# A change to a kernel

A Trainium2 kernel in Tile. Each change is traced through the code before it is run; then its result is given, and at the end why.

## The inputs

From the reference program:

~~~python
kernel_name = 'mk_xattn_ffn_d4_seqx_r8_a8e6a6'
~~~

The reference program's inputs, by name, type and shape:

~~~text
x: float32 [4, 512, 128]
ctx_1024: float32 [4, 77, 128]
mask_1xSxS2_ff0: float32 [1, 512, 77]
mask_BxSxS2_bk0: bool [4, 512, 77]
L0_xattn_fm_w: float32 [8, 8]
L0_xattn_fm_b: float32 [8]
L0_xattn_fc_w: float32 [128, 256]
L0_xattn_fc_b: float32 [128]
L0_ffn_Wg: float32 [128, 8]
L0_ffn_Ws1: float32 [128, 256]
L0_ffn_Ws3: float32 [128, 256]
L0_ffn_Ws2: float32 [256, 128]
L0_ffn_We1: float32 [8, 128, 256]
L0_ffn_We3: float32 [8, 128, 256]
L0_ffn_We2: float32 [8, 256, 128]
L1_xattn_Wq: float32 [128, 128]
L1_xattn_bq: float32 [128]
L1_xattn_Wk: float32 [128, 128]
L1_xattn_bk: float32 [128]
L1_xattn_Wv: float32 [128, 128]
L1_xattn_bv: float32 [128]
L1_xattn_Wo: float32 [128, 128]
L1_xattn_bo: float32 [128]
L1_ffn_gate_w: float32 [8, 128]
L1_ffn_gate_b: float32 [8]
L1_ffn_w1: float32 [8, 128, 512]
L1_ffn_b1: float32 [8, 512]
L1_ffn_w2: float32 [8, 512, 128]
L1_ffn_b2: float32 [8, 128]
L2_xattn_kernel_q: float32 [1, 1, 128, 128]
L2_xattn_kernel_k: float32 [1, 1, 128, 128]
L2_xattn_kernel_v: float32 [1, 1, 128, 128]
L2_xattn_bias_q: float32 [128]
L2_xattn_bias_k: float32 [128]
L2_xattn_bias_v: float32 [128]
L2_ffn_W1: float32 [512, 128]
L2_ffn_b1: float32 [512]
L2_ffn_W2: float32 [128, 512]
L2_ffn_b2: float32 [128]
L2_ffn_scale: float32 []
L3_xattn_Wq: float32 [128, 128]
L3_xattn_Wkv: float32 [128, 256]
L3_xattn_Wproj: float32 [128, 128]
L3_xattn_bproj: float32 [128]
L3_ffn_ln1_g: float32 [128]
L3_ffn_ln1_b: float32 [128]
L3_ffn_ln2_g: float32 [128]
L3_ffn_ln2_b: float32 [128]
L3_ffn_wq: float32 [128, 128]
L3_ffn_bq: float32 [128]
L3_ffn_wk: float32 [128, 128]
L3_ffn_bk: float32 [128]
L3_ffn_wv: float32 [128, 128]
L3_ffn_bv: float32 [128]
L3_ffn_wo: float32 [128, 128]
L3_ffn_bo: float32 [128]
L3_ffn_gate_w: float32 [128, 8]
L3_ffn_gate_b: float32 [8]
L3_ffn_w1: float32 [8, 128, 512]
L3_ffn_b1: float32 [8, 512]
L3_ffn_w2: float32 [8, 512, 128]
L3_ffn_b2: float32 [8, 128]
~~~

## The kernel

This version passes the check below. Parts that the changes do not touch are left out, as marked.

~~~python
import math
from contextlib import ExitStack
import concourse.bass as bass
import concourse.tile as tile
from concourse import mybir
from concourse._compat import with_exitstack
F32 = mybir.dt.float32
BF16 = mybir.dt.bfloat16
U8 = mybir.dt.uint8
I32 = mybir.dt.int32
AF = mybir.ActivationFunctionType
ALU = mybir.AluOpType
AX = mybir.AxisListType
B, S, D, NK, H = 4, 512, 128, 77, 16
NK1 = NK + 1
NT = S // 128
NG = 4
E = 8
CAP = max(1, math.ceil(1.25 * (B * S / E)))
EPS = 1e-5
TS = 256
# ... lines 22 to 24 left out
def _layout(names):
    at, offs = 0, {}
# ... lines 27 to 30 left out
PACKS = {
    "pc": [("m4", 4), ("m2", 2), ("t77", 6), ("t78", 6)],
    "pi": [("i77", 4 * NK), ("i78", 4 * NK1), ("i128", 512), ("sel", 4 * NK1), ("id", 128)],
    "p0": [("ident", 128), ("upper", 128), ("shift", 32), ("rev", 8), ("bd", 256), ("fc", 256),
           ("sgn", 1), ("fb", 1)],
    "p1": [("wg", 8), ("ws1", 256), ("ws3", 256), ("ws2", 256)],
    "p2": [("wq", 128), ("wk", 128), ("wv", 128), ("wo", 128), ("qb", 1), ("kb", 1)],
    "p3": [("wg", 8), ("w1", 4096), ("w2", 4096), ("b1", 32), ("b2", 8)],
    "p4": [("wq", 128), ("wk", 128), ("wv", 128), ("bq", 1), ("bk", 1), ("mask", 512)],
    "p5": [("w1", 512), ("w2", 512), ("b1", 4), ("scale", 1)],
    "p6": [("wq", 128), ("wk", 128), ("wv", 128), ("wo", 128)],
# ... lines 42 to 52 stand in the diff
def tile_kernel(ctx: ExitStack, tc: tile.TileContext, ins, out):
    nc = tc.nc
    wp = ctx.enter_context(tc.tile_pool(name="weights", bufs=1))
    res = ctx.enter_context(tc.tile_pool(name="residual", bufs=1))
    base = ctx.enter_context(tc.tile_pool(name="base", bufs=2))
    small = ctx.enter_context(tc.tile_pool(name="small", bufs=4))
    psc = ctx.enter_context(tc.tile_pool(name="psc", bufs=2, space=bass.MemoryType.PSUM))
    pmm = ctx.enter_context(tc.tile_pool(name="pmm", bufs=1, space=bass.MemoryType.PSUM))
    def load_pack(name, pool, tag):
        w = pool.tile([128, LAYOUTS[name][1]], F32, tag=tag, name=name)
        nc.sync.dma_start(out=w, in_=ins[name])
        offs = LAYOUTS[name][0]
        return lambda n: w[:, offs[n][0] : offs[n][1]]
    ctx_tok = wp.tile([NK, B, D], F32, tag="ctx_tok", name="ctx_tok")
    nc.sync.dma_start(out=ctx_tok, in_=ins["ctx"].rearrange("b k d -> k b d"))
    p0 = load_pack("p0", wp, "p0")
    cst = load_pack("pc", wp, "pc")
    xs = []
    for b in range(B):
        xb = res.tile([128, NT, D], F32, tag=f"x{b}", name=f"x{b}")
        nc.scalar.dma_start(out=xb, in_=ins["x"][b].rearrange("(i p) d -> p i d", p=128))
# ... lines 74 to 79 stand in the diff
    pr = load_pack("pr", wp, "pr")
    p4 = load_pack("p4", wp, "p4")
    p5 = load_pack("p5", wp, "p5")
    p6 = load_pack("p6", wp, "p6")
    p7 = load_pack("p7", wp, "p7")
    def row(n):
        return rows_t[0:1, ROW_LAYOUT[0][n][0] : ROW_LAYOUT[0][n][1]]
    ident = p0("ident")
    rev = p0("rev")
    ones = wp.tile([128, 128], F32, tag="ones", name="ones")
# ... lines 90 to 93 left out
    with tc.tile_pool(name="tmp", bufs=1) as tp:
# ... lines 95 to 104 left out
    onesb = wp.tile([128, 128], BF16, tag="onesb", name="onesb")
    nc.vector.memset(onesb, 1.0)
    route = ctx.enter_context(tc.tile_pool(name="route", bufs=1))
# ... lines 108 to 127 left out
    keep = early.enter_context(tc.tile_pool(name="keep", bufs=1))
    p3 = load_pack("p3", keep, "p3")
    m3s = []
    for i in range(2):
        m = wp.tile([128, NT, 128], BF16, tag=f"m3_{i}", name=f"m3_{i}")
        nc.gpsimd.memset(m, 0.0)
        m3s.append(m)
    banks = [0, 1, 2, 3]
    def mm_tile(k=None):
        if k is None:
            k = banks.pop(0)
            banks.append(k)
# ... lines 140 to 145 stand in the diff
        for i in range(NT):
            nc.vector.bn_stats(stats[:, i, :], xb[:, i, :])
        for i in range(NT):
            nc.vector.bn_aggr(mv[:, i, :], stats[:, i, :])
        std = small.tile([128, NT], F32, tag="std", name="std")
        nc.gpsimd.tensor_scalar(std, mv[:, :, 1], EPS, None, ALU.add)
        rstd = small.tile([128, NT], F32, tag="rstd", name="rstd")
        nc.gpsimd.tensor_tensor(rstd, std, power.to_broadcast([128, NT]), ALU.pow)
        if xhat is None:
# ... lines 155 to 160 left out
    def transposed(xhat, g=None, be=None, pool=None):
        ps = mm_tile()
        for i in range(NT):
            nc.tensor.transpose(ps[:, i * 128 : (i + 1) * 128], xhat[:, i, :], ident)
        if pool is None:
            hT = base.tile([128, S], F32, tag="hT", name="hT", bufs=3)
        else:
            hT = pool.tile([128, S], F32, tag="hT0", name="hT0", bufs=B)
# ... lines 169 to 176 left out
    for nk in (NK, NK1):
        ctx3[nk] = wp.tile([128, B, 3, nk], F32, tag=f"ctx3_{nk}", name=f"ctx3_{nk}")
        nc.gpsimd.memset(ctx3[nk], 0.0)
    for b in range(B):
        ps = mm_tile()
        nc.tensor.transpose(ps[:, :NK], ctx_tok[:, b, :], ident[:NK, :NK])
        nc.vector.tensor_copy(ctxT[:, b, :NK], ps[:, :NK])
        for nk in (NK, NK1):
            nc.gpsimd.tensor_copy(
                ctx3[nk][:, b, :, :NK], ctxT[:, b, None, :NK].to_broadcast([128, 3, NK])
            )
    def values3(pool, nk, wv, bias):
        a = (3 * nk + 1) // 2
        out = []
        for c, (off, n) in enumerate(((0, a), (a, 3 * nk - a), (0, nk))):
            vv = pool.tile([128, B * NG, 32], F32, tag=f"vv{c}", name=f"vv{c}", bufs=1)
            nc.gpsimd.memset(vv, 0.0)
            ps = mm_tile()
# ... lines 195 to 203 stand in the diff
                vh = vv[:, :, :27].rearrange("p x (r w) -> p x r w", w=9)
                nc.vector.tensor_tensor(
                    vh[:n, :, :, 0:8], pv[:n, :, 0:3, :],
                    tm[:, None, :, None].to_broadcast([n, B * NG, 3, 8]), ALU.mult,
                )
                nc.vector.tensor_copy(vh[:n, :, :, 8], tm[:, None, :].to_broadcast([n, B * NG, 3]))
            else:
                nc.vector.tensor_copy(vv[:n, :, 0:8], pv[:n, :, 3, :])
                nc.gpsimd.memset(vv[:n, :, 8:9], 1.0)
            out.append(vv)
        return out
    def head_keys(kbd, src, bias, mask, nh):
        for r in range(nh):
            o = kbd(r)
            if bias is None:
                if r % 2 == 0:
                    nc.scalar.mul(o, src, mask[:, r : r + 1])
                else:
                    nc.vector.tensor_scalar(o, src, mask[:, r : r + 1], None, ALU.mult)
            elif r % 2 == 0:
                nc.scalar.activation(o, src, AF.Identity, scale=mask[:, r : r + 1], bias=bias[:, r : r + 1])
            else:
                nc.vector.tensor_scalar(
                    o, src, mask[:, r : r + 1], bias[:, r : r + 1], ALU.mult, ALU.add
                )
    GAP = 2
    class Unit:
        def __init__(self, pool, b, slots, dv, scale, prepare, shape, finish, late=None):
            self.pool, self.b, self.slots, self.dv, self.scale = pool, b, slots, dv, scale
            self.prepare, self.shape, self.finish, self.late = prepare, shape, finish, late
            self.two = dv == 16
            self.mk, self.p, self.takes = None, {}, []
        def start(self):
# ... lines 237 to 243 stand in the diff
                    nc.tensor.matmul(sc[:, cols], lhsT=lhs, rhs=rhs, start=True, stop=self.mk is None)
            n = self.shape.width
            for g, sc in zip(pair, tiles):
                if self.mk is not None:
                    nc.tensor.matmul(
# ... lines 249 to 255 stand in the diff
            m4 = m3.rearrange("p q (g c) -> p q g c", g=NG)
            nc.vector.tensor_copy(m4[:, :, :, 0:4], mx)
            nc.vector.tensor_tensor(mx, mx, m4[:, :, :, 0:4], ALU.subtract)
            nc.vector.tensor_copy(m4[:, :, :, 4:8], mx)
            nc.vector.tensor_tensor(m4[:, :, :, 8:12], mx, m4[:, :, :, 4:8], ALU.subtract)
            yield GAP
            pm = mm_tile()
# ... lines 263 to 268 left out
        def scores_t(self, i, k):
            sc = sc_tile()
            n = self.shape.rows(i)
            for g in (2 * k, 2 * k + 1):
                lhs, rhs = self.shape.scores_t(self, i, g)
                nc.tensor.matmul(sc[:n, g % 2, :], lhsT=lhs, rhs=rhs, start=True, stop=False)
            return sc
        def exponentials(self, i, k, sc):
            n = self.shape.rows(i)
            cols = self.shape.owners(i)
# ... lines 279 to 292 left out
        def values(self, i, half):
# ... lines 294 to 299 left out
            cols = slice(0, S) if first else slice(half * 256, half * 256 + 256)
# ... lines 301 to 306 left out
            if done:
                if not self.takes:
                    self.o_tok = self.pool.tile([128, NT, H * self.dv], F32, tag="o_tok", name="o_tok")
# ... lines 310 to 314 left out
        def take(self, r0):
# ... lines 316 to 330 left out
            pv = po.rearrange("p (x c) -> p x c", c=32)[:, :, : nh * w]
            pv = pv.rearrange("p x (r e) -> p x r e", e=w)
# ... lines 333 to 350 left out
    side, waits = [], {}
# ... lines 352 to 354 left out
    def side_step(gen):
        try:
            waits[gen] = next(gen) or GAP
        except StopIteration:
            side.remove(gen)
    def side_drain(gen):
        while gen in side:
            side_step(gen)
    def turn():
        for gen in side:
            waits[gen] -= 1
        for gen in list(side):
            if waits[gen] <= 0:
                side_step(gen)
                return
# ... lines 370 to 376 stand in the diff
                starts[u] = units[u].start()
                side_add(starts[u])
        def score_slot(n, pair):
            if n >= len(seq):
                return
            u, i = seq[n]
            if i == 0 and pair[0] == 2:
# ... lines 384 to 390 stand in the diff
                u, i = seq[m]
                if i == units[u].shape.score_steps - 1:
                    readies[u] = units[u].ready()
                    side_add(readies[u], 1, front=True)
            for u in range(len(units)):
                begun = u == 0 or seq.index((u - 1, 0)) <= m
                if begun and (u < 3 or ends[u - 3] - 1 <= n):
# ... lines 398 to 403 stand in the diff
                    u, i = seq[n]
                    if i == 0:
                        side_drain(readies[u])
                    if i < units[u].shape.steps:
                        un = units[u]
                if 0 < n:
                    v, j = seq[n - 1]
                    if j < units[v].shape.steps:
                        old = units[v]
# ... lines 413 to 417 left out
                for k in range(2):
                    if un is not None:
                        sc = un.scores_t(i, k)
# ... lines 421 to 423 left out
                    if un is not None:
                        un.exponentials(i, k, sc)
                    if old is not None and old.values(j, k):
                        side_add(old.tail())
                        w = v + 2
                        if w < len(units) and units[w].late is not None:
                            lates[w] = units[w].late(units[w])
                            side_add(lates[w])
                    turn()
# ... lines 433 to 440 stand in the diff
            for i in range(NT):
                nc.tensor.transpose(
                    ps[:, i * 128 : (i + 1) * 128], o_tok[:, i, c * 128 : (c + 1) * 128], ident
                )
            nc.scalar.copy(aT[:, c, :], ps)
            yield
        ps = mm_tile()
        for i in range(NT):
# ... lines 449 to 457 stand in the diff
    class Cross:
        def __init__(self, nk, dv, kbd, vv, masks=None):
            self.nk, self.kbd, self.vv, self.masks = nk, kbd, vv, masks
            self.two = dv == 16
            self.qpt = 2 if self.two else 1
            self.hw = 4 // self.qpt * nk
            self.width = 4 * nk
            a = (3 * nk + 1) // 2
            if self.two:
                self.chunks = [(r * nk, nk, True, True, r) for r in range(4)]
            else:
                self.chunks = [
                    (0, a, True, False, 0), (a, 3 * nk - a, False, True, 0), (3 * nk, nk, True, True, 3)
                ]
            self.steps, self.score_steps = len(self.chunks), NT
            self.ind = ind[nk]
        def scores(self, un, i, g, t):
            r = slice(32 * g, 32 * g + 32)
            cols = slice(t * self.hw, (t + 1) * self.hw)
# ... lines 477 to 483 stand in the diff
            return self.chunks[i][1]
        def owners(self, i):
            off, n = self.chunks[i][:2]
            return slice(off, off + n)
        def scores_t(self, un, i, g):
# ... lines 489 to 491 left out
            r = slice(32 * g, 32 * g + 32)
# ... lines 493 to 495 left out
        def values(self, un, i, g):
            return self.vv(un.b, i, g)
    class Own:
        width, masks, steps, score_steps, qpt = S, None, 16, 16, 1
        def __init__(self):
            self.ind = ind[128]
        def scores(self, un, i, g, t):
            rs = slice(32 * g, 32 * g + 32)
            qc, r = i // 4, i % 4
# ... lines 505 to 511 stand in the diff
        def owners(self, i):
            return slice(i // 4 * 128, (i // 4 + 1) * 128)
        def scores_t(self, un, i, g):
            rs = slice(32 * g, 32 * g + 32)
            r, kc = i // 4, i % 4
            return un.kbd[rs, r, kc * 128 : (kc + 1) * 128], un.q[rs, :]
# ... lines 518 to 528 left out
        nc.vector.tensor_reduce(m, v, axis=AX.X, op=ALU.max)
# ... lines 530 to 533 left out
        nc.vector.tensor_reduce(m2, eq, axis=AX.X, op=ALU.max)
# ... lines 535 to 538 left out
    def after_all(i, others):
        for o in others:
            tc.add_manual_dep(i.ins, o.ins.name, DATA, reason="rows written one by one")
# ... lines 542 to 546 left out
    class Router:
# ... lines 548 to 597 left out
        def tiles(self, n):
# ... lines 599 to 620 left out
            at = route.tile([128, n], F32, tag="at", name="at")
# ... lines 622 to 633 left out
            nc.vector.tensor_tensor(le, cur, wide(v, n), ALU.mult)
            nc.vector.tensor_reduce(at, le, axis=AX.X, op=ALU.add)
            nc.vector.scalar_tensor_tensor(at, tl, -float(TS), at, ALU.mult, ALU.add)
            far = route.tile([128, n, 2], F32, tag="far", name=f"far_{self.k}")
            nc.vector.tensor_tensor(
                far, at[:, :, None].to_broadcast([128, n, 2]), wide(pr("sl"), n, 2), ALU.is_le
            )
            nc.vector.tensor_scalar(far, far, FAR, None, ALU.mult)
# ... lines 642 to 654 stand in the diff
        at = nc.sync.value_load(tab[0:1, 0, t : t + 1], min_val=0, max_val=xbuf.shape[0] - TS)
        src = xbuf[bass.ds(at, TS), :].rearrange("(p two) d -> p (two d)", two=2)
        after_all(nc.sync.dma_start(out=xt, in_=src), sent)
        wt = pool.tile([128, wcols], F32, tag="wt", name="wt", bufs=4)
        e = nc.sync.value_load(tab[0:1, 1, t : t + 1], min_val=0, max_val=(E - 1) * 128)
        nc.sync.dma_start(out=wt, in_=w[bass.ds(e, 128), :])
# ... lines 661 to 672 left out
    def route0(b):
        xr = base.tile([128, NT, 130], F32, tag="xr", name="xr")
        layernorm(xs[b], xr[:, :, :D])
        yield LN_GAP
        hT = transposed(xr[:, :, :D], pool=keep)
        hT0.append(hT)
# ... lines 679 to 685 stand in the diff
        oh1 = small.tile([128, NT, E], F32, tag="oh1", name="oh1", bufs=2)
        oh2 = small.tile([128, NT, E], F32, tag="oh2", name="oh2", bufs=2)
        m1 = first_max(oh1, gate, NT)
        gate2 = small.tile([128, NT, E], F32, tag="gate2", name="gate2", bufs=2)
        nc.vector.scalar_tensor_tensor(gate2, oh1, -4.0, gate, ALU.mult, ALU.add)
        m2 = first_max(oh2, gate2, NT)
        den = small.tile([128, NT], F32, tag="den", name="den")
        nc.vector.tensor_tensor(den, m1, m2, ALU.add)
# ... lines 694 to 697 left out
        at = small.tile([128, NT, E], F32, tag="at0", name="at0", bufs=2)
        places = yield from router0.count(b, both)
        nc.vector.tensor_tensor(at, places, wide(pr("reg"), NT), ALU.add)
        for k, (oh, m) in enumerate(((oh1, m1), (oh2, m2))):
            if k == 0:
                rows = xr
            else:
                rows = base.tile([128, NT, 130], F32, tag="xr2", name="xr2")
# ... lines 706 to 711 left out
            to = small.tile([128, NT], I32, tag="to", name="to")
            nc.vector.tensor_scalar(to, slot, -1.0, None, ALU.add)
            router0.send(rows, to)
    with tc.tile_pool(name="att0", bufs=2) as ap:
# ... lines 716 to 718 left out
        vb = row("vb0")
# ... lines 720 to 723 left out
        kbd0 = ap.tile([128, 2, B, 2, NK], F32, tag="kbd", name="kbd", bufs=1)
# ... lines 725 to 734 left out
        vv0 = ap.tile([NK, B, H, 32], F32, tag="vv", name="vv", bufs=1)
        nc.gpsimd.memset(vv0, 0.0)
        nc.gpsimd.memset(vv0[:, :, :, 16:17], 1.0)
        for b in range(B):
            ps = mm_tile()
            nc.tensor.matmul(ps[:NK, :256], lhsT=ctxT[:, b, :NK], rhs=bd, start=True, stop=False)
            nc.tensor.matmul(ps[:NK, :256], lhsT=ones[0:1, :NK], rhs=vb, start=False, stop=True)
            nc.scalar.activation(
                vv0[:, b, :, 0:16], ps[:NK, :256].rearrange("p (h e) -> p h e", e=16), AF.Exp
# ... lines 744 to 749 stand in the diff
            un.q = []
            for t in range(2):
                ps = mm_tile()
                nc.tensor.matmul(ps, lhsT=bd[:, t * 128 : (t + 1) * 128], rhs=hT, start=True, stop=True)
                q = ap.tile([128, S], F32, tag=f"q{t}", name=f"q{t}", bufs=3)
                nc.scalar.activation(q, ps, AF.Exp, bias=fb)
# ... lines 756 to 762 stand in the diff
            lambda b, c, g: vv0[:, b, 8 * (c // 2) + 2 * g + c % 2, :],
        )
        attend(
            [Unit(ap, b, NT, 16, 1.0 / math.sqrt(128.0), features, shape, finish0) for b in range(B)], 5, 4
        )
    with tc.tile_pool(name="moe0", bufs=2) as mpool:
        tab, far = router0.tiles(N0)
        def gated(hT, w1, w3, n):
            hid = mpool.tile([128, 2, n], F32, tag=f"hid{n}", name="hid")
            for c in range(2):
                cs = slice(c * 128, (c + 1) * 128)
                sc = sc_tile()
# ... lines 775 to 780 left out
        def shared(b):
            hid = gated(hT0[b], p1("ws1"), p1("ws3"), S)
            py = mm_tile()
            for i in range(NT):
                ts = slice(i * 128, (i + 1) * 128)
# ... lines 786 to 796 left out
        def layer1(t):
# ... lines 798 to 801 left out
            hT = mpool.tile([128, TS], F32, tag="hTt", name="hTt")
# ... lines 803 to 808 left out
        def layer2(t):
            hid, w, idx, wgt = first.pop(t)
            py = mm_tile()
# ... lines 812 to 827 left out
        for b in range(B):
            for k in range(2):
                yb = mpool.tile([128, NT, D], F32, tag="yb", name="yb", bufs=4)
                r0 = k * B * S + b * S
                after_all(
# ... lines 833 to 839 stand in the diff
        kbd = ap.tile([128, B, 4, nk], F32, tag="kbd", name="kbd", bufs=1)
        kbm = None
        if kb is not None:
            kbm = ap.tile([128, 4], F32, tag="kbm", name="kbm", bufs=1)
            nc.vector.tensor_scalar(kbm, cst("m4"), kb, None, ALU.mult)
        head_keys(lambda r: kbd[:, :, r, :], psv, kbm, cst("m4"), 4)
        vv = values3(ap, nk, pk("wv"), bv)
        ns = [(3 * nk + 1) // 2, 3 * nk // 2, nk]
        def prepare(un):
# ... lines 849 to 854 stand in the diff
            ps = mm_tile()
            nc.tensor.matmul(ps, lhsT=pk("wq"), rhs=hT, start=True, stop=True)
            q = ap.tile([128, S], F32, tag="q", name="q", bufs=3)
            if qb is None:
                nc.scalar.copy(q, ps)
            else:
                nc.scalar.activation(q, ps, AF.Identity, bias=qb)
            un.q = [q]
            yield
        shape = Cross(
            nk, 8, lambda b, t: kbd[:, b].rearrange("p r k -> p (r k)"),
            lambda b, c, g: vv[c][: ns[c], b * NG + g, :], masks,
        )
        attend([Unit(ap, b, NT, 8, 1.0 / math.sqrt(8.0), prepare, shape, finish) for b in range(B)], 5, 4)
    router1 = Router(1, xbuf1)
    kept1 = []
    def route1(b):
        xr = base.tile([128, NT, 258], F32, tag="xw", name="xw")
        layernorm(xs[b], xr[:, :, :D])
        nc.gpsimd.tensor_copy(xr[:, :, D : 2 * D], xs[b])
        kept1.append(nc.sync.dma_start(out=ybuf1[b * S : (b + 1) * S].rearrange("(i p) d -> p i d", p=128), in_=xs[b]))
        yield LN_GAP
# ... lines 877 to 883 stand in the diff
        nc.vector.tensor_tensor(lg, lg, lmax[:, :, None].to_broadcast([128, NT, E]), ALU.subtract)
        nc.scalar.activation(lg, lg, AF.Exp)
        top = small.tile([128, NT], F32, tag="top", name="top")
        nc.vector.tensor_reduce(top, lg, axis=AX.X, op=ALU.add)
        nc.vector.reciprocal(xr[:, :, 256], top)
        nc.vector.tensor_copy(xr[:, :, 257], pr("id")[:, b * NT : (b + 1) * NT])
        places = yield from router1.count(b, oh)
        pos = router1.pick(places, oh, "pos")
        first = router1.pick(wide(pr("cap"), NT), oh, "first")
        far = small.tile([128, NT], F32, tag="far1", name="far1")
        nc.vector.tensor_scalar(far, pos, CAP + 0.5, FAR, ALU.is_gt, ALU.mult)
        nc.vector.tensor_tensor(far, far, pos, ALU.add)
        to = small.tile([128, NT], I32, tag="to", name="to")
# ... lines 897 to 908 stand in the diff
        for cp in range(2):
            sc = sc_tile()
            for cc in range(2):
                c = cp + 2 * cc
                nc.tensor.matmul(
                    sc[:, cc, :n], lhsT=w1[:, c * 128 : (c + 1) * 128], rhs=hT, start=True, stop=True
# ... lines 915 to 919 left out
    def relu_layer2(pool, hid, w2, b2, n):
        py = mm_tile()
# ... lines 922 to 928 left out
    with tc.tile_pool(name="moe1", bufs=2) as mpool:
# ... lines 930 to 938 left out
        def layer1(e):
# ... lines 940 to 951 left out
            hT = mpool.tile([128, CAP], F32, tag="hTe", name="hTe")
# ... lines 953 to 957 left out
        def layer2(e):
            xe, idx, hid = held.pop(e)
            yT = relu_layer2(mpool, hid, p3("w2")[:, e * 512 :], p3("b2")[:, e : e + 1], CAP)
            pt = mm_tile()
            for i, (o, n) in enumerate(cuts):
                nc.tensor.transpose(pt[:n, i * D : (i + 1) * D], yT[:, o : o + n], ident)
            ye = mpool.tile([128, 3, D], F32, tag="ye", name="ye", bufs=3)
            for i, (o, n) in enumerate(cuts):
                nc.vector.scalar_tensor_tensor(
                    ye[:n, i, :], pt[:n, i * D : (i + 1) * D], xe[:n, i, 256:257], xe[:n, i, D : 2 * D],
# ... lines 968 to 973 stand in the diff
            if e:
                layer2(e - 1)
        for b in range(B):
            after_all(
                nc.sync.dma_start(out=xs[b], in_=ybuf1[b * S : (b + 1) * S].rearrange("(i p) d -> p i d", p=128)),
# ... lines 979 to 982 left out
    with tc.tile_pool(name="att2", bufs=2) as ap:
        kp = ap.tile([128, B, NK], F32, tag="kp2", name="kp2", bufs=1)
        ps = mm_tile()
        psv = ps[:, : B * NK].rearrange("p (b k) -> p b k", k=NK)
        nc.tensor.matmul(psv, lhsT=p4("wk"), rhs=ctxT[:, :, :NK], start=True, stop=True)
        nc.scalar.activation(kp, psv, AF.Relu, bias=p4("bk"))
# ... lines 989 to 991 left out
            nc.tensor.matmul(ps[:NK, :D], lhsT=ctxT[:, b, :NK], rhs=p4("wv"), start=True, stop=False)
            nc.tensor.matmul(ps[:NK, :D], lhsT=ones[0:1, :NK], rhs=row("bv2"), start=False, stop=True)
            nc.scalar.activation(vp[:, b, :], ps[:NK, :D], AF.Relu)
        for b in range(B):
            hT = transposed(layernorm(xs[b]))
# ... lines 997 to 1002 left out
            lt = ap.tile([NK, S], F32, tag="lt2", name="lt2")
            nc.scalar.activation(lt, ps[:NK, :], AF.Relu, scale=1.0 / math.sqrt(128.0))
            nc.vector.tensor_tensor(lt, lt, p4("mask")[:NK, :], ALU.add)
            ps = mm_tile()
            for i in range(NT):
                ts = slice(i * 128, (i + 1) * 128)
                nc.tensor.matmul(ps[:, ts], lhsT=lt[:, ts], rhs=vp[:, b, :], start=True, stop=True)
            xf = xs[b].rearrange("p i d -> p (i d)")
            nc.vector.scalar_tensor_tensor(xf, ps, 0.0, xf, ALU.max, ALU.add)
# ... lines 1012 to 1017 stand in the diff
            nc.tensor.matmul(ps[:32, :D], lhsT=p0("shift")[0:32, :], rhs=tok, start=True, stop=True)
            sh = fp.tile([32, D], F32, tag="sh", name="sh")
            nc.vector.tensor_scalar_mul(sh, ps[:32, :D], p5("scale")[0:32, :])
            c1 = fp.tile([32, 4, D], F32, tag="c1", name="c1")
            nc.vector.tensor_tensor(
                c1,
                sh[:, None, :].to_broadcast([32, 4, D]),
                ident[0:32, 2:10:2][:, :, None].to_broadcast([32, 4, D]),
# ... lines 1026 to 1043 left out
            for cp in range(2):
                sc = sc_tile()
                for cc in range(2):
                    c = 2 * cp + cc
                    nc.tensor.matmul(
                        sc[:, cc, :], lhsT=w1e[:, c * 128 : (c + 1) * 128], rhs=hT, start=True, stop=True
                    )
                for cc in range(2):
                    c = 2 * cp + cc
                    nc.scalar.activation(hid[:, c, :], sc[:, cc, :], AF.Gelu, bias=p5("b1")[:, c : c + 1])
            py = mm_tile()
            for i in range(NT):
                ts = slice(i * 128, (i + 1) * 128)
# ... lines 1057 to 1065 stand in the diff
        def mask_of(b):
            mtu = ap.tile([NK1, S], U8, tag="mtu", name="mtu")
            nc.sync.dma_start(out=mtu, in_=ins["mask_t"][b])
            mT = ap.tile([NK1, S], BF16, tag="mT", name="mT")
            nc.gpsimd.tensor_copy(mT, mtu)
# ... lines 1071 to 1078 stand in the diff
    def route3(b):
        y = ys[b]
        xr = base.tile([128, NT, 257], F32, tag="xw", name="xw")
        layernorm(y, xr[:, :, :D])
        nc.gpsimd.tensor_tensor(xr[:, :, D : 2 * D], xs[b], y, ALU.add)
        yield LN_GAP
# ... lines 1085 to 1091 stand in the diff
        nc.vector.tensor_copy(xr[:, :, 256], pr("id")[:, b * NT : (b + 1) * NT])
        at = small.tile([128, NT, E], F32, tag="at0", name="at0", bufs=2)
        places = yield from router3.count(b, oh)
        nc.vector.tensor_tensor(at, places, wide(pr("reg"), NT), ALU.add)
        slot = router3.pick(at, oh, "slot")
        to = small.tile([128, NT], I32, tag="to", name="to")
        nc.vector.tensor_scalar(to, slot, -1.0, None, ALU.add)
        router3.send(xr, to)
    ys = {}
    with tc.tile_pool(name="att4", bufs=2) as ap:
        vvs = []
        for i in range(2):
            vv = ap.tile([128, NT, 4, NG, 32], F32, tag=f"vv{i}", name=f"vv{i}", bufs=1)
            nc.gpsimd.memset(vv, 0.0)
            for r in range(4):
# ... lines 1107 to 1114 stand in the diff
            xhat = layernorm(xs[b])
            y = ys[b] = res.tile([128, NT, D], F32, tag=f"y{b}", name=f"y{b}")
# ... lines 1117 to 1122 stand in the diff
            ps = mm_tile()
            nc.tensor.matmul(ps, lhsT=p7("wq"), rhs=un.hT, start=True, stop=True)
            un.q = ap.tile([128, S], F32, tag="q", name="q", bufs=3)
            nc.scalar.activation(un.q, ps, AF.Identity, bias=p7("qb"))
# ... lines 1127 to 1149 stand in the diff
        tab, far = router3.tiles(N3)
        out_rows = out.rearrange("b s d -> (b s) d")
        given = []
        held = {}
        def layer1(t):
            xt, w = tile_rows(mpool, tab, xbuf3, ins["w3"], t, 257, 1029, router3.sent)
            ps = mm_tile()
            for i in range(2):
                nc.tensor.transpose(ps[:, i * 128 : (i + 1) * 128], xt[:, i, :D], ident)
            hT = mpool.tile([128, TS], F32, tag="hTt", name="hTt")
# ... lines 1160 to 1163 left out
        def layer2(t):
            xt, w, idx, hid = held.pop(t)
            yT = relu_layer2(mpool, hid, w[:, 512:1024], w[:, 1028:1029], TS)
            pt = mm_tile()
            for i in range(2):
                nc.tensor.transpose(pt[:, i * 128 : (i + 1) * 128], yT[:, i * 128 : (i + 1) * 128], ident)
            ye = mpool.tile([128, 2, D], F32, tag="ye", name="ye", bufs=3)
            nc.vector.tensor_tensor(
                ye, pt[:, :TS].rearrange("p (i d) -> p i d", i=2), xt[:, :, D : 2 * D], ALU.add
# ... lines 1173 to 1178 stand in the diff
            if t:
                layer2(t - 1)
def _host_layout(inputs):
    import numpy as np
    f = {k: np.asarray(v) for k, v in inputs.items()}
    z = lambda *s: np.zeros(s, np.float32)
    def rows_first(w, n):
        return w.reshape(n, 128, -1).transpose(1, 0, 2).reshape(128, -1)
    def col(v):
        return v.reshape(-1, 128).T
    ident = np.eye(128, dtype=np.float32)
# ... lines 1190 to 1207 left out
    for nk in (NK, NK1):
# ... lines 1209 to 1215 left out
    parts = {
# ... lines 1217 to 1226 left out
        "p2": dict(wq=f["L1_xattn_Wq"].T, wk=f["L1_xattn_Wk"].T,
                   wv=f["L1_xattn_Wv"].T, wo=f["L1_xattn_Wo"].T,
                   qb=col(f["L1_xattn_bq"]), kb=col(f["L1_xattn_bk"])),
        "p3": dict(wg=f["L1_ffn_gate_w"].T, w1=w1("L1_ffn_"), w2=rows_first(f["L1_ffn_w2"], 4 * E),
                   b1=col(f["L1_ffn_b1"]), b2=f["L1_ffn_b2"].T),
        "p4": dict(wq=f["L2_xattn_kernel_q"][0, 0], wk=f["L2_xattn_kernel_k"][0, 0],
                   wv=f["L2_xattn_kernel_v"][0, 0], bq=col(f["L2_xattn_bias_q"]),
                   bk=col(f["L2_xattn_bias_k"]), mask=mask),
        "p5": dict(w1=f["L2_ffn_W1"].T, w2=rows_first(f["L2_ffn_W2"].T, 4), b1=col(f["L2_ffn_b1"]),
                   scale=np.broadcast_to(f["L2_ffn_scale"].reshape(1, 1), (128, 1))),
        "p6": dict(wq=f["L3_xattn_Wq"], wk=f["L3_xattn_Wkv"][:, :128],
                   wv=f["L3_xattn_Wkv"][:, 128:], wo=f["L3_xattn_Wproj"]),
        "p7": dict(wq=f["L3_ffn_wq"], wk=f["L3_ffn_wk"], wv=f["L3_ffn_wv"],
                   wo=f["L3_ffn_wo"], qb=col(f["L3_ffn_bq"]), kb=col(f["L3_ffn_bk"]),
# ... lines 1241 to 1252 stand in the diff
        got = parts[name]
        assert all(got[n].shape == (128, w) for n, w in fields), name
# ... lines 1255 to 1263 stand in the diff
    mq[:, :, :NK] = m
    arrays["mask_t"] = np.ascontiguousarray(mq.transpose(0, 2, 1))
    arrays["x"] = np.ascontiguousarray(f["x"])
    arrays["ctx"] = np.ascontiguousarray(f["ctx_1024"])
    w3 = [f["L3_ffn_w1"], f["L3_ffn_w2"].reshape(E, 4, 128, 128).transpose(0, 2, 1, 3).reshape(E, 128, 512),
          f["L3_ffn_b1"].reshape(E, 4, 128).transpose(0, 2, 1), f["L3_ffn_b2"].reshape(E, 128, 1)]
    w0 = [f["L0_ffn_We1"], f["L0_ffn_We3"],
          f["L0_ffn_We2"].reshape(E, 2, 128, 128).transpose(0, 2, 1, 3).reshape(E, 128, 256)]
# ... lines 1272 to 1288 left out
~~~

## The check

Each version is built for the chip and then run in the instruction-level simulator with its race detector on. The run must end, and the outputs must be finite and agree with the reference within bounds. A version can fail by a data race, a semaphore race, a deadlock, NaN or inf, wrong values, a read of memory that it has not written, or a refusal by the build. The simulator fills memory that was never written with NaN and refuses most reads of bytes that still belong to an earlier tile. Tile gives a tile its slot at its first write; tiles of one tag take their slots in the order in which the code first writes them, while other ready work may be reordered; a deadlock over slots is found when the kernel is built.

## Change 1, to the kernel above

~~~diff
--- before.py
+++ after.py
@@ -42,11 +42,11 @@
     "p7": [("wq", 128), ("wk", 128), ("wv", 128), ("wo", 128), ("qb", 1), ("kb", 1),
            ("g1", 1), ("be1", 1), ("g2", 1), ("be2", 1)],
     "p8": [("wg", 8)],
+    "pb": [("fcb", 128), ("bv1", 128), ("bo1", 128), ("b2f", 128), ("bp3", 128), ("bv3", 128), ("bo3", 128)],
     "pr": [("cap", 8), ("reg", 8), ("thr", 8), ("tri", 64), ("ei", 8), ("tile", N0), ("sl1", 3), ("sl", 2),
-           ("id", B * NT)],
+           ("id", B * NT), ("gb1", 1), ("gb3", 1)],
 }
-ROWS = [("fcb", 128), ("vb0", 256), ("bv1", 128), ("bo1", 128), ("gb1", 8), ("bv2", 128), ("b2f", 128),
-        ("bp3", 128), ("bv3", 128), ("bo3", 128), ("gb3", 8)]
+ROWS = [("vb0", 256), ("bv2", 128)]
 LAYOUTS = {k: _layout(v) for k, v in PACKS.items()}
 ROW_LAYOUT = _layout(ROWS)
 @with_exitstack
@@ -74,6 +74,7 @@
         xs.append(xb)
     rows_t = wp.tile([1, ROW_LAYOUT[1]], F32, tag="rows", name="rows")
     nc.sync.dma_start(out=rows_t, in_=ins["rows"])
+    pb = load_pack("pb", wp, "pb")
     p1 = load_pack("p1", wp, "p1")
     p2 = load_pack("p2", wp, "p2")
     p8 = load_pack("p8", wp, "p8")
@@ -140,6 +141,14 @@
         return pmm.tile([128, 512], F32, tag=f"mm{k}", name=f"mm{k}")
     def sc_tile():
         return psc.tile([128, 2, 512], F32, tag="sc", name="sc")
+    steady = wp.tile([128, 512], BF16, tag="steady", name="steady")
+    nc.vector.memset(steady, 1.0)
+    def warm(n):
+        sc = sc_tile()
+        for j in range(n):
+            nc.tensor.matmul(sc[:, j % 2, :], lhsT=onesb, rhs=steady, start=True, stop=True)
+    def add_bias(xb, n):
+        nc.gpsimd.tensor_tensor(xb, xb, pb(n)[:, None, :].to_broadcast([128, NT, D]), ALU.add)
     def layernorm(xb, xhat=None):
         stats = small.tile([128, NT, 6], F32, tag="stats", name="stats")
         mv = small.tile([128, NT, 2], F32, tag="mv", name="mv")
@@ -195,9 +204,13 @@
             for b in range(B):
                 cols = slice(b * 128, (b + 1) * 128)
                 lhs = ctx3[nk][:, b].rearrange("p r k -> p (r k)")[:, off : off + n]
-                nc.tensor.matmul(ps[:n, cols], lhsT=lhs, rhs=wv, start=True, stop=bias is None)
-                if bias is not None:
-                    nc.tensor.matmul(ps[:n, cols], lhsT=ones[0:1, :n], rhs=bias, start=False, stop=True)
+                nc.tensor.matmul(ps[:n, cols], lhsT=lhs, rhs=wv, start=True, stop=True)
+            if bias is not None:
+                vb3 = pool.tile([128, B, D], F32, tag="vb3", name="vb3", bufs=1)
+                nc.vector.tensor_tensor(
+                    vb3, ps.rearrange("p (b d) -> p b d", d=D), bias[:, None, :].to_broadcast([128, B, D]), ALU.add
+                )
+                ps = vb3.rearrange("p b d -> p (b d)")
             pv = ps.rearrange("p (x r e) -> p x r e", r=4, e=8)
             if c < 2:
                 tm = cst(f"t{nk}")[:n, 3 * c : 3 * c + 3]
@@ -237,7 +250,7 @@
             yield from self.prepare(self)
             self.mx = self.pool.tile([128, NT, NG, 4], F32, tag="mx", name="mx")
         def scores(self, i, pair):
-            tiles = [mm_tile(k) for k in (0, 1)]
+            tiles = [mm_tile() for g in pair]
             for t in range(self.shape.qpt):
                 for g, sc in zip(pair, tiles):
                     lhs, rhs, cols = self.shape.scores(self, i, g, t)
@@ -249,7 +262,24 @@
                         sc[:, :n], lhsT=self.mk[:, i * 128 : (i + 1) * 128], rhs=self.shape.masks[0],
                         start=False, stop=True,
                     )
-                self.shape.largest(self, i, g, sc[:, :n])
+                self.shape.largest(self, i, slice(g, g + 1), sc[:, None, :n])
+        def all_scores(self, i):
+            tiles = [sc_tile(), sc_tile()]
+            for t in range(self.shape.qpt):
+                for g in range(NG):
+                    lhs, rhs, cols = self.shape.scores(self, i, g, t)
+                    nc.tensor.matmul(
+                        tiles[g // 2][:, g % 2, cols], lhsT=lhs, rhs=rhs, start=True, stop=self.mk is None
+                    )
+            n = self.shape.width
+            for k, sc in enumerate(tiles):
+                if self.mk is not None:
+                    for g in (0, 1):
+                        nc.tensor.matmul(
+                            sc[:, g, :n], lhsT=self.mk[:, i * 128 : (i + 1) * 128], rhs=self.shape.masks[0],
+                            start=False, stop=True,
+                        )
+                self.shape.largest(self, i, slice(2 * k, 2 * k + 2), sc[:, :, :n])
         def ready(self):
             mx = self.mx
             m3 = m3s[self.b % 2]
@@ -370,7 +400,7 @@
     def attend(units, lead, turns):
         seq = [(u, i) for u, un in enumerate(units) for i in range(un.slots)]
         ends = [sum(un.slots for un in units[: u + 1]) for u in range(len(units))]
-        banks[:] = [3]
+        banks[:] = [0, 1, 3]
         starts, readies, lates = {}, {}, {}
         def launch(u):
             if u < len(units) and u not in starts:
@@ -384,7 +414,11 @@
                 launch(u)
                 side_drain(starts[u])
             if i < units[u].shape.score_steps:
-                units[u].scores(i, pair)
+                if n >= lead:
+                    units[u].scores(i, pair)
+                elif pair[0] == 2:
+                    units[u].all_scores(i)
+                    warm(3)
         def slot_end(n):
             m = n + lead
             if m < len(seq):
@@ -398,6 +432,9 @@
                     launch(u)
         with tc.manual_schedule(engines={mybir.EngineType.PE}):
             launch(0)
+            while starts[0] in side:
+                warm(8)
+                side_step(starts[0])
             for n in range(-lead, len(seq) + 1):
                 un = old = None
                 if 0 <= n < len(seq):
@@ -433,8 +470,9 @@
                 slot_end(n)
             while side:
                 turn()
+                warm(2)
         banks[:] = [0, 1, 2, 3]
-    def project_add(o_tok, nch, wo, bias, xb):
+    def project_add(o_tok, nch, wo, xb):
         aT = base.tile([128, 2, S], F32, tag="aT", name="aT", bufs=1)
         for c in range(nch):
             ps = mm_tile()
@@ -449,9 +487,9 @@
             ts = slice(i * 128, (i + 1) * 128)
             for c in range(nch):
                 nc.tensor.matmul(
-                    ps[:, ts], lhsT=aT[:, c, ts], rhs=wo[:, c * 128 : (c + 1) * 128], start=c == 0, stop=False
-                )
-            nc.tensor.matmul(ps[:, ts], lhsT=ones[0:1, :], rhs=bias, start=False, stop=True)
+                    ps[:, ts], lhsT=aT[:, c, ts], rhs=wo[:, c * 128 : (c + 1) * 128], start=c == 0,
+                    stop=c == nch - 1,
+                )
         xf = xb.rearrange("p i d -> p (i d)")
         nc.vector.tensor_tensor(xf, ps, xf, ALU.add)
         yield
@@ -477,7 +515,7 @@
             return un.q[t][r, i * 128 : (i + 1) * 128], self.kbd(un.b, t)[r, :], cols
         def largest(self, un, i, g, sc):
             nc.vector.tensor_reduce(
-                un.mx[:, i, g, :], sc.rearrange("p (r k) -> p r k", k=self.nk), axis=AX.X, op=ALU.max,
+                un.mx[:, i, g, :], sc.rearrange("p g (r k) -> p g r k", k=self.nk), axis=AX.X, op=ALU.max,
                 negate=True,
             )
         def rows(self, i):
@@ -505,7 +543,7 @@
             return un.q[rs, qc * 128 : (qc + 1) * 128], un.kbd[rs, r, :], slice(0, S)
         def largest(self, un, i, g, sc):
             nc.vector.tensor_reduce(
-                un.mx[:, i // 4, g, i % 4 : i % 4 + 1], sc, axis=AX.X, op=ALU.max, negate=True
+                un.mx[:, i // 4, g, i % 4], sc, axis=AX.X, op=ALU.max, negate=True
             )
         def rows(self, i):
             return 128
@@ -642,13 +680,18 @@
             return tab, far
     def logits(hT, wg, gb):
         ps = mm_tile()
+        nc.tensor.matmul(ps[:E, :], lhsT=wg, rhs=hT, start=True, stop=True)
+        lT = base.tile([E, S], F32, tag="lT", name="lT")
+        if gb is None:
+            nc.scalar.copy(lT, ps[:E, :])
+        else:
+            nc.scalar.activation(lT, ps[:E, :], AF.Identity, bias=gb)
+        yield
+        ps = mm_tile()
         for i in range(NT):
-            es = slice(i * E, (i + 1) * E)
-            nc.tensor.matmul(
-                ps[:, es], lhsT=hT[:, i * 128 : (i + 1) * 128], rhs=wg, start=True, stop=gb is None
-            )
-            if gb is not None:
-                nc.tensor.matmul(ps[:, es], lhsT=ones[0:1, :], rhs=gb, start=False, stop=True)
+            nc.tensor.transpose(
+                ps[:, i * E : (i + 1) * E], lT[:, i * 128 : (i + 1) * 128], ident[:E, :E]
+            )
         return ps[:, : NT * E]
     def tile_rows(pool, tab, xbuf, w, t, width, wcols, sent):
         xt = pool.tile([128, 2 * width], F32, tag="xt", name="xt", bufs=3)
@@ -679,7 +722,8 @@
         yield
         gate = small.tile([128, NT, E], F32, tag="gate", name="gate", bufs=2)
         gf = gate.rearrange("p i e -> p (i e)")
-        nc.scalar.activation(gf, logits(hT, p1("wg"), None), AF.Exp, scale=-1.0)
+        lg = yield from logits(hT, p1("wg"), None)
+        nc.scalar.activation(gf, lg, AF.Exp, scale=-1.0)
         yield
         nc.vector.tensor_scalar(gf, gf, 1.0, None, ALU.add)
         nc.vector.reciprocal(gf, gf)
@@ -744,6 +788,7 @@
             )
         def features(un):
             xhat = layernorm(xs[un.b])
+            add_bias(xs[un.b], "fcb")
             yield LN_GAP
             hT = transposed(xhat)
             yield
@@ -756,7 +801,7 @@
                 un.q.append(q)
                 yield
         def finish0(b, o_tok):
-            yield from project_add(o_tok, 2, p0("fc"), row("fcb"), xs[b])
+            yield from project_add(o_tok, 2, p0("fc"), xs[b])
             yield from route0(b)
         shape = Cross(
             NK, 16, lambda b, t: kbd0[:, t, b].rearrange("p r k -> p (r k)"),
@@ -833,7 +878,7 @@
                     nc.sync.dma_start(out=yb, in_=ybuf0[r0 : r0 + S].rearrange("(i p) d -> p i d", p=128)), given
                 )
                 nc.vector.tensor_tensor(xs[b], xs[b], yb, ALU.add)
-    def plain_cross(ap, nk, pk, kb, qb, bv, finish, mask_of=None, masks=None):
+    def plain_cross(ap, nk, pk, kb, qb, bv, bias, finish, mask_of=None, masks=None):
         ps = mm_tile()
         psv = ps[:, : B * nk].rearrange("p (b k) -> p b k", k=nk)
         nc.tensor.matmul(psv, lhsT=pk("wk"), rhs=ctxT[:, :, :nk], start=True, stop=True)
@@ -849,6 +894,7 @@
             if mask_of is not None:
                 un.mk = mask_of(un.b)
             xhat = layernorm(xs[un.b])
+            add_bias(xs[un.b], bias)
             yield LN_GAP
             hT = transposed(xhat)
             yield
@@ -877,7 +923,8 @@
         hT = transposed(xr[:, :, :D])
         yield
         lg = small.tile([128, NT, E], F32, tag="lg", name="lg", bufs=2)
-        nc.scalar.copy(lg.rearrange("p i e -> p (i e)"), logits(hT, p3("wg"), row("gb1")))
+        lt = yield from logits(hT, p3("wg"), pr("gb1")[:E])
+        nc.scalar.copy(lg.rearrange("p i e -> p (i e)"), lt)
         yield
         oh = small.tile([128, NT, E], F32, tag="oh1", name="oh1", bufs=2)
         lmax = first_max(oh, lg, NT)
@@ -897,12 +944,12 @@
         nc.vector.tensor_tensor(to, far, first, ALU.add)
         router1.send(xr, to)
     def finish1(b, o_tok):
-        yield from project_add(o_tok, 1, p2("wo"), row("bo1"), xs[b])
+        yield from project_add(o_tok, 1, p2("wo"), xs[b])
         yield from route1(b)
     with tc.tile_pool(name="att1", bufs=2) as ap:
         plain_cross(
-            ap, NK, p2, p2("kb"), p2("qb"), row("bv1"),
-            finish1,
+            ap, NK, p2, p2("kb"), p2("qb"), pb("bv1"),
+            "bo1", finish1,
         )
     def relu_layer1(pool, hT, w1, b1, n):
         hid = pool.tile([128, 4, n], F32, tag=f"hid{n}", name="hid")
@@ -968,6 +1015,7 @@
                     ALU.mult, ALU.add,
                 )
                 after_all(give_rows(ybuf1, ye[:n, i, :], idx[:n, i : i + 1], given), kept1)
+        warm(16)
         for e in range(E + 1):
             if e < E:
                 layer1(e)
@@ -1012,6 +1060,7 @@
     with tc.tile_pool(name="ffn2", bufs=2) as fp:
         for b in range(B):
             xhat = layernorm(xs[b])
+            add_bias(xs[b], "b2f")
             hT = transposed(xhat)
             tok = xhat[0:32, 0, :]
             ps = mm_tile()
@@ -1057,9 +1106,8 @@
                 for c in range(4):
                     nc.tensor.matmul(
                         py[:, ts], lhsT=hid[:, c, ts], rhs=w2e[:, c * 128 : (c + 1) * 128],
-                        start=c == 0, stop=False,
+                        start=c == 0, stop=c == 3,
                     )
-                nc.tensor.matmul(py[:, ts], lhsT=ones[0:1, :], rhs=row("b2f"), start=False, stop=True)
             xf = xs[b].rearrange("p i d -> p (i d)")
             nc.vector.tensor_tensor(xf, py, xf, ALU.add)
     with tc.tile_pool(name="att3", bufs=2) as ap:
@@ -1071,8 +1119,8 @@
             return mT
         sel = pb16("sel")[:NK1, :]
         plain_cross(
-            ap, NK1, p6, None, None, None,
-            lambda b, o_tok: project_add(o_tok, 1, p6("wo"), row("bp3"), xs[b]),
+            ap, NK1, p6, None, None, None, "bp3",
+            lambda b, o_tok: project_add(o_tok, 1, p6("wo"), xs[b]),
             mask_of, (sel, sel),
         )
     router3 = Router(3, xbuf3)
@@ -1085,7 +1133,8 @@
         hT = transposed(xr[:, :, :D], p7("g2"), p7("be2"))
         yield
         lg = small.tile([128, NT, E], F32, tag="lg", name="lg", bufs=2)
-        nc.scalar.copy(lg.rearrange("p i e -> p (i e)"), logits(hT, p8("wg"), row("gb3")))
+        lt = yield from logits(hT, p8("wg"), pr("gb3")[:E])
+        nc.scalar.copy(lg.rearrange("p i e -> p (i e)"), lt)
         yield
         oh = small.tile([128, NT, E], F32, tag="oh1", name="oh1", bufs=2)
         first_max(oh, lg, NT)
@@ -1107,8 +1156,6 @@
                 at = 9 * (r % 3) + 8
                 nc.gpsimd.memset(vv[:, :, r, :, at : at + 1], 1.0)
             vvs.append(vv)
-        kbm = ap.tile([128, 4], F32, tag="kbm", name="kbm", bufs=1)
-        nc.vector.tensor_scalar(kbm, cst("m4"), p7("kb"), None, ALU.mult)
         scale = 1.0 / math.sqrt(8.0)
         def begin(un):
             b = un.b
@@ -1117,6 +1164,7 @@
             nc.gpsimd.tensor_copy(y, xhat)
             yield LN_GAP
             xhat = layernorm(y)
+            add_bias(y, "bo3")
             yield LN_GAP
             un.hT = transposed(xhat, p7("g1"), p7("be1"))
             yield
@@ -1127,23 +1175,29 @@
             yield
             ps = mm_tile()
             nc.tensor.matmul(ps, lhsT=p7("wk"), rhs=un.hT, start=True, stop=True)
-            kbd = un.kbd = ap.tile([128, 4, S], F32, tag="kbd", name="kbd", bufs=3)
-            head_keys(lambda r: kbd[:, r, :], ps, kbm, cst("m4"), 4)
+            k = ap.tile([128, S], F32, tag="k", name="k", bufs=1)
+            nc.scalar.activation(k, ps, AF.Identity, bias=p7("kb"))
+            un.kbd = ap.tile([128, 4, S], F32, tag="kbd", name="kbd", bufs=3)
+            for r in range(4):
+                nc.gpsimd.tensor_scalar(un.kbd[:, r, :], k, cst("m4")[:, r : r + 1], None, ALU.mult)
             yield
         def own_values(un):
             ps = mm_tile()
             for i in range(NT):
                 ts = slice(i * 128, (i + 1) * 128)
-                nc.tensor.matmul(ps[:, ts], lhsT=un.hT[:, ts], rhs=p7("wv"), start=True, stop=False)
-                nc.tensor.matmul(ps[:, ts], lhsT=ones[0:1, :], rhs=row("bv3"), start=False, stop=True)
+                nc.tensor.matmul(ps[:, ts], lhsT=un.hT[:, ts], rhs=p7("wv"), start=True, stop=True)
             vv = un.vv = vvs[un.b % 2]
             pv = ps.rearrange("p (i g r e) -> p i r g e", g=NG, r=4, e=8)
+            bv = pb("bv3").rearrange("p (g r e) -> p r g e", g=NG, r=4)
             for r in range(4):
                 at = 9 * (r % 3)
-                nc.vector.tensor_copy(vv[:, :, r, :, at : at + 8], pv[:, :, r])
+                nc.vector.tensor_tensor(
+                    vv[:, :, r, :, at : at + 8], pv[:, :, r],
+                    bv[:, r][:, None].to_broadcast([128, NT, NG, 8]), ALU.add,
+                )
             yield
         def finish4(b, o_tok):
-            yield from project_add(o_tok, 1, p7("wo"), row("bo3"), ys[b])
+            yield from project_add(o_tok, 1, p7("wo"), ys[b])
             yield from route3(b)
         attend([Unit(ap, b, 16, 8, scale, begin, Own(), finish4, own_values) for b in range(B)], 18, 2)
     with tc.tile_pool(name="moe3", bufs=2) as mpool:
@@ -1173,6 +1227,7 @@
             )
             for i in range(2):
                 give_rows(out_rows, ye[:, i, :], idx[:, i : i + 1], given)
+        warm(16)
         for t in range(N3 + 1):
             if t < N3:
                 layer1(t)
@@ -1241,12 +1296,17 @@
                    g1=col(f["L3_ffn_ln1_g"]), be1=col(f["L3_ffn_ln1_b"]),
                    g2=col(f["L3_ffn_ln2_g"]), be2=col(f["L3_ffn_ln2_b"])),
         "p8": dict(wg=f["L3_ffn_gate_w"]),
+        "pb": {k: np.broadcast_to(f[n], (128, 128)) for k, n in dict(
+            fcb="L0_xattn_fc_b", bv1="L1_xattn_bv", bo1="L1_xattn_bo", b2f="L2_ffn_b2", bp3="L3_xattn_bproj",
+            bv3="L3_ffn_bv", bo3="L3_ffn_bo").items()},
         "pr": {k: np.broadcast_to(np.asarray(v, np.float32), (128, len(v))) for k, v in dict(
             cap=np.arange(E) * CAP - 1, reg=np.arange(E) * B * S, thr=np.arange(8) * TS, ei=np.arange(E),
             tri=np.tril(np.ones((E, E)), -1).reshape(-1), tile=np.arange(N0)).items()},
     }
     parts["pr"]["sl1"] = one(p[:, None] + np.array([0, 128, 256])[None])
     parts["pr"]["sl"] = one(2 * p[:, None] + np.arange(2)[None])
+    for k, n in (("gb1", "L1_ffn_gate_b"), ("gb3", "L3_ffn_gate_b")):
+        parts["pr"][k] = np.pad(f[n], (0, 128 - E)).reshape(128, 1)
     parts["pr"]["id"] = one(p[:, None] + 128 * np.arange(B * NT)[None])
     arrays = {}
     for name, fields in PACKS.items():
@@ -1255,9 +1315,7 @@
         arrays[name] = np.ascontiguousarray(np.concatenate([got[n] for n, _ in fields], axis=1))
     vb = z(H, 2, 8)
     vb[:] = f["L0_xattn_fm_b"]
-    rows = dict(fcb=f["L0_xattn_fc_b"], vb0=vb.reshape(-1), bv1=f["L1_xattn_bv"], bo1=f["L1_xattn_bo"],
-                gb1=f["L1_ffn_gate_b"], bv2=f["L2_xattn_bias_v"], b2f=f["L2_ffn_b2"],
-                bp3=f["L3_xattn_bproj"], bv3=f["L3_ffn_bv"], bo3=f["L3_ffn_bo"], gb3=f["L3_ffn_gate_b"])
+    rows = dict(vb0=vb.reshape(-1), bv2=f["L2_xattn_bias_v"])
     arrays["rows"] = np.concatenate([rows[n] for n, _ in ROWS]).reshape(1, -1)
     m = f["mask_BxSxS2_bk0"]
     mq = np.zeros((B, S, NK1), m.dtype)
~~~

### Trace

1. The hunks, roughly in the diff's order.
   - PACKS: new "pb" of 7x128 columns, "pr" gains gb1 and gb3, ROWS shrinks to vb0 and bv2.
   - `pb = load_pack("pb", wp, "pb")`.
   - `steady` (BF16 [128,512]); `warm(n)` matmuls into an `sc` tile; `add_bias` on GpSimd.
   - `values3`: the rank-1 bias matmul is replaced by a VectorE add from `ps` into `vb3` [128, B, D].
   - `scores`: rotating mm banks. `all_scores`: two `sc` tiles (two banks each). `largest` gets a group slice.
   - `attend`: `banks[:] = [0, 1, 3]`, warm calls, a loop draining `starts[0]`.
   - `project_add`: no bias matmul.
   - `logits`: a generator with `lT` [8,512] and four transposes.
   - Callers: features, plain_cross, route0, route1, route3, ffn2, att3.
   - att4: `k` replaces `kbm`, GpSimd builds kbd, `own_values` adds bv3.
   - Host: pb, gb1, gb3 and rows.

2. Host layout and space. Do the new packs match their fields? `np.broadcast_to(f[n], (128, 128))` meets the 128-wide fields. gb1 and gb3 are padded to 128 and reshaped (128,1), as the assert on `got[n].shape` asks, and they are set before the PACKS loop. Rows go from 1296 to 384 floats (5184 to 1536 bytes), pb adds 3584, steady 1024 and pr 8: a net growth of 968 bytes in wp before padding. `lT` adds 2x2048 in base, and vb3 and k add 2048 each in their own pools. The total cannot be formed from the printed lines.

3. `warm`. Are its operands written? `onesb` is memset before `route`, and `steady` just before `warm` is defined. Both are bf16, and the output [128,512] fp32 fills exactly one bank. Every matmul has start=True, so nothing accumulates. The tile has no reader, so its slot depends on its PE writes only, and the next `sc` user is a later PE write. No cycle arises.

4. `all_scores`. It takes both `sc` slots, then `warm(3)` needs a third first write. That write waits for the release of the first tile, whose last reader is `largest` on VectorE. The reduce needs only matmuls issued before it, so it can finish. In att0, nk=77 and qpt=2 give hw=154: columns 0:154 and 154:308 of one bank, each start=True. The second start clears bits and not data, as the Trainium skill's PSUM page states, and the first group is already complete. With masks (att3), qpt=1 and the mask matmul follows in the same bank with start=False; the other group lies in the other bank. The partial sum survives.

5. `largest` shapes. Cross: `un.mx[:, i, g, :]` with a two-group slice is [128,2,4], and `sc[:, :, :308]` reduces [128,2,4,77] to the same. Own: `un.mx[:, i // 4, g, i % 4]` is [128,2] against [128,2,512] reduced. With `slice(g, g + 1)` both lengths become 1. These agree.

6. Banks 0, 1, 3. Can a pair in `scores` collide? Two successive pops of a three-entry list differ, and later users of a one-slot tag wait for the reduce. The printed generators read their mm tile before yielding. That includes `logits`: its first ps is evacuated to `lT` before the yield, and the second is consumed by the caller at once. Parts of `ready` and `values` are left out.

7. `logits`. `ps[:E, :]` is written by a matmul with lhsT=wg [128,8], and `lT` [8,512] is copied from exactly those 8 rows. Each transpose of [8,128] with `ident[:E, :E]` writes all 128 partitions of 8 columns. The return slices 32 columns, all written. No unwritten byte is read.

8. `values3`. The matmuls write `ps[:n, cols]`, four times, cols 0:128 up to 384:512. In att1, nk=77 gives a=(231+1)//2=116, so n is 116, 115 and 77 for c=0, 1, 2. The new reader is
   `nc.vector.tensor_tensor(vb3, ps.rearrange("p (b d) -> p b d", d=D), bias[:, None, :]..., ALU.add)`.
   Neither `ps` nor `vb3` carries `[:n]`. `ps` is `pmm.tile([128, 512])`, so the add reads partitions 0..127.

   Who writes rows 116..127 of this tile before the read? lhsT is `[:, off : off + n]`, 116 columns, so the output has 116 partitions. No memset of `ps` stands between `mm_tile()` and the add. On partitions M up to the rounded quadrant, the Trainium skill's PSUM page says that the written-bit is set with the data untouched, so a bit does not supply data there. For c=2, rows 77..127 lack data, and rows 96..127 are a whole untouched quadrant.

   Is the path taken? att1 passes `pb("bv1")` as bv, and `values3(ap, nk, pk("wv"), bv)` receives it as bias, not None. att3 passes None and skips it.

   Does something earlier occupy those bytes? pmm has bufs=1 per tag mm0..mm3, and the rotation has carried earlier tiles through these banks, such as the full [128,512] outputs of `transposed` and `project_add`. The rows above n therefore still belong to an earlier tile. The old code read only `pv[:n, ...]`, so these rows were never touched. Later use of vb3 is also limited to `[:n]`, so the stray rows would not reach the output, but the read itself is what the simulator refuses.

9. Remaining places. `add_bias` updates xs after `bn_stats` and the normalising step have been issued on it; Tile orders the write after those reads, and `project_add` adds later, so the bias arrives once. GpSimd touches only SBUF there and in kbd, since `k` is copied out of PSUM by ScalarE first. `own_values`: `bv[:, r][:, None]` broadcasts to [128,4,4,8], as `vv[:, :, r, :, at : at + 8]` has, and ps is fully written over 128 rows. In `project_add` and ffn2 the accumulation now ends at the last chunk with stop set. These hold.

10. Weighing. The full-height read of `ps` in `values3` happens on every schedule, at the first chunk of att1 (12 rows) and again at c=1 and c=2. No printed line of the build forbids it, and layer 0 does not reach it. No printed line gives an earlier deadlock or race. The forecast is that the run stops in att1 on a VectorE read of PSUM rows that the current tile never wrote.

Verdict before the run: it reads memory that it has not written, or goes out of bounds (chance of passing: 6 in 100).

### Result

The version read memory that it had not written, or went out of bounds.

~~~text
RuntimeError: Attempt to read data for psum tensor mm0_3329 (id: 310) accessed memory that's potentially conflicting with
  - mm0_1945 (line 141, id: 216)
  - mm0_3239 (line 141, id: 304)
~~~

## Trying a fix

Step 8 found this fault. The message's `mm0_3329` is the `ps` of `values3`, and `mm0_1945` and `mm0_3239`, both from line 141, are earlier tiles of tag mm0 whose bytes remain above row `n`. A repair can keep the add within `[:n]` on output, PSUM input and bias.

~~~diff
--- before.py
+++ after.py
@@ -209,5 +209,6 @@
                 vb3 = pool.tile([128, B, D], F32, tag="vb3", name="vb3", bufs=1)
                 nc.vector.tensor_tensor(
-                    vb3, ps.rearrange("p (b d) -> p b d", d=D), bias[:, None, :].to_broadcast([128, B, D]), ALU.add
+                    vb3[:n], ps[:n, :].rearrange("p (b d) -> p b d", d=D),
+                    bias[:n, None, :].to_broadcast([n, B, D]), ALU.add,
                 )
                 ps = vb3.rearrange("p b d -> p (b d)")
~~~

The add now reads only the n rows that the four matmuls wrote, 116, 115 and 77 of them, and the printed readers of `pv` stop at n too. All three operands are [n, 4, 128]. No tile grows, so space is as before. The risk left is a second fault in the layers after att1, which the stopped run never reached: the att4 key and value code, the `logits` transposes or the values themselves. The trace found none there, so a pass is likely. Chance of passing: 85 in 100.

The patched version passed the check.

The run confirms that bounding the add to `n` rows suffices for the check; the patched version was not run on a chip. The patch cures the fault by removing the read itself, and gives up no overlap or part of the change. No other printed place needs it. The forecast counts "the `logits` transposes" among code after att1; `route0` already calls `yield from logits(hT, p1("wg"), None)` in layer 0. Only the biased calls come later.

## Why change 1 failed

The deciding rule is the check's own: the simulator refuses most reads of bytes that still belong to an earlier tile, this VectorE read among them, whether or not a result depends on them. Before the change, the `[:n]` on every reader of `pv` kept `values3` within it.

A chip would likely be unharmed (not run): lanes are independent on VectorE, as the Trainium skill's VectorE page states, and later code takes only the first n rows.

The trace in hindsight. The forecast before the run was right, and by the right cause. Step 8 decided it, by setting the n columns of lhsT against an add with no `[:n]`.

Step 10 rightly finds the full-height read at every chunk of att1; the message does not say at which of them the run stopped. Step 6 left parts of `ready` and `values` open, since those lines are left out. The patched version differs from the failing one only in the bounded add, so the doubts on `warm`, `all_scores`, the bank rotation, `logits` and space close for the check's run, not for a chip.

To carry over. When a matmul that fills only n partitions of a reused PSUM tile gets a new reader, compare the reader's partition range with n, even if later code discards the extra rows.
